# Attention score matmuls split per batch element and interleaved with masking, in a software-pipelined four-layer GNN kernel

A Trainium2 kernel in raw Bass, reviewed for correctness before it was run.

## The reference

~~~python
import numpy as np
import jax
import jax.numpy as jnp
def _softmax(x, axis=-1):
    return jax.nn.softmax(x, axis=axis)
def _gelu(x):
    return jax.nn.gelu(x, approximate=True)
def _silu(x):
    return jax.nn.silu(x)
def _sigmoid(x):
    return jax.nn.sigmoid(x)
def _layernorm(x, axis=-1, eps=1e-05):
    m = jnp.mean(x, axis=axis, keepdims=True)
    v = jnp.var(x, axis=axis, keepdims=True)
    return (x - m) / jnp.sqrt(v + eps)
def _scatter_add(tgt, idx, src, axis=0):
    return tgt.at[idx].add(src)
def _segment_sum(src, seg, n):
    return jax.ops.segment_sum(src, seg, n)
kernel_name = 'mk_adj_resnorm_d4_adj_r2_bdc6b2'
def setup_inputs(seed: int=0):
    np.random.seed(seed)
    _w = jnp.asarray
    def _rec_inputs():
        import jax
        import jax.numpy as jnp
        _gk = jax.random.key(seed)
        x = -0.001547 + 1.001 * jax.random.normal(jax.random.fold_in(_gk, 1), (128, 128, 256), jnp.float32)
        _a = jax.random.bernoulli(jax.random.fold_in(_gk, 2), 0.125, (128, 128))
        _a = jnp.logical_or(_a, jnp.swapaxes(_a, -1, -2))
        _a = jnp.logical_or(_a, jnp.eye(128, dtype=bool))
        _af = _a.astype(jnp.float32)
        _af = _af * jax.random.uniform(jax.random.fold_in(_gk, 3), (128, 128), jnp.float32, 0.05, 0.237401)
        adj = _af
        return (x, adj)
    x, adj = _rec_inputs()
    def _L0_gnn_setup():
        import jax, jax.numpy as jnp
        import numpy as np
        key = jax.random.key(seed)
        k1, k2, k3, k4 = jax.random.split(key, 4)
        B, D, N = (4, 128, 256)
        scale = 1.0 / np.sqrt(2 * D)
        x = jax.random.normal(k1, (B, D, N), dtype=jnp.float32)
        W1 = jax.random.normal(k2, (D, D), dtype=jnp.float32) * scale
        W2 = jax.random.normal(k3, (D, D), dtype=jnp.float32) * scale
        b = jax.random.normal(k4, (D,), dtype=jnp.float32) * scale
        return {'x': x, 'W1': W1, 'W2': W2, 'b': b}
    _L0_gnn_all = _L0_gnn_setup()
    _L0_gnn_in = {k: v for k, v in _L0_gnn_all.items() if k in ('b',)}
    del _L0_gnn_all
    def _L1_gnn_setup():
        import jax, jax.numpy as jnp
        import numpy as np
        B, N, D, O = (8, 2048, 256, 256)
        key = jax.random.key(seed)
        k1, k2, k3, k4 = jax.random.split(key, 4)
        x = jax.random.normal(k1, (B, N, D), dtype=jnp.float32)
        adj = jax.random.uniform(k2, (N, N), dtype=jnp.float32)
        weight = jax.random.normal(k3, (D, O), dtype=jnp.float32) * 0.02
        bias = jax.random.normal(k4, (O,), dtype=jnp.float32) * 0.02
        return {'x': x, 'adj': adj, 'weight': weight, 'bias': bias}
    _L1_gnn_all = _L1_gnn_setup()
    _L1_gnn_in = {k: v for k, v in _L1_gnn_all.items() if k in ('weight', 'bias')}
    del _L1_gnn_all
    def _L2_gnn_setup():
        import jax, jax.numpy as jnp
        import numpy as np
        B, N, D, H = (16, 1025, 256, 8)
        LN_EPS = 1e-05
        def _make_mask(key, n):
            n_proto = n - 1
            adj = jax.random.bernoulli(key, 0.03, (n_proto, n_proto)).astype(jnp.float32)
            adj = jnp.clip(adj + adj.T + jnp.eye(n_proto, dtype=jnp.float32), 0.0, 1.0)
            mask = jnp.zeros((n, n), dtype=jnp.float32)
            mask = mask.at[0, :].set(1.0).at[:, 0].set(1.0)
            mask = mask.at[1:, 1:].set(adj)
            return mask
        key = jax.random.key(seed)
        ks = jax.random.split(key, 7)
        s = 1.0 / np.sqrt(D)
        return {'x': jax.random.normal(ks[0], (B, N, D), dtype=jnp.float32), 'w_qkv': jax.random.uniform(ks[1], (D, 3 * D), dtype=jnp.float32, minval=-s, maxval=s), 'w_proj': jax.random.uniform(ks[2], (D, D), dtype=jnp.float32, minval=-s, maxval=s), 'b_proj': jnp.zeros((D,), dtype=jnp.float32), 'ln_gamma': jnp.ones((D,), dtype=jnp.float32), 'ln_beta': jnp.zeros((D,), dtype=jnp.float32), 'attn_mask': _make_mask(ks[3], N)}
    _L2_gnn_all = _L2_gnn_setup()
    _L2_gnn_in = {k: v for k, v in _L2_gnn_all.items() if k in ('w_qkv', 'w_proj', 'b_proj', 'ln_gamma', 'ln_beta')}
    del _L2_gnn_all
    def _L3_gnn_setup():
        import jax, jax.numpy as jnp
        import numpy as np
        B, N, D, H = (4, 1024, 256, 8)
        HD = D // H
        key = jax.random.key(seed)
        ks = jax.random.split(key, 10)
        x = jax.random.normal(ks[0], (B, N, D), dtype=jnp.float32)
        adj = (jax.random.uniform(ks[1], (N, N)) < 0.1).astype(jnp.float32)
        s = 1.0 / np.sqrt(D)
        Wq = jax.random.normal(ks[2], (D, D), dtype=jnp.float32) * s
        Wk = jax.random.normal(ks[3], (D, D), dtype=jnp.float32) * s
        Wv = jax.random.normal(ks[4], (D, D), dtype=jnp.float32) * s
        Wo = jax.random.normal(ks[5], (D, D), dtype=jnp.float32) * s
        bq = jnp.zeros((D,), jnp.float32)
        bk = jnp.zeros((D,), jnp.float32)
        bv = jnp.zeros((D,), jnp.float32)
        bo = jnp.zeros((D,), jnp.float32)
        return {'x': x, 'adj': adj, 'Wq': Wq, 'bq': bq, 'Wk': Wk, 'bk': bk, 'Wv': Wv, 'bv': bv, 'Wo': Wo, 'bo': bo}
    _L3_gnn_all = _L3_gnn_setup()
    _L3_gnn_in = {k: v for k, v in _L3_gnn_all.items() if k in ('Wq', 'bq', 'Wk', 'bk', 'Wv', 'bv', 'Wo', 'bo')}
    del _L3_gnn_all
    return {'x': x, 'adj': adj, 'L0_gnn_b': _L0_gnn_in['b'], 'L1_gnn_weight': _L1_gnn_in['weight'], 'L1_gnn_bias': _L1_gnn_in['bias'], 'L2_gnn_w_qkv': _L2_gnn_in['w_qkv'], 'L2_gnn_w_proj': _L2_gnn_in['w_proj'], 'L2_gnn_b_proj': _L2_gnn_in['b_proj'], 'L2_gnn_ln_gamma': _L2_gnn_in['ln_gamma'], 'L2_gnn_ln_beta': _L2_gnn_in['ln_beta'], 'L3_gnn_Wq': _L3_gnn_in['Wq'], 'L3_gnn_bq': _L3_gnn_in['bq'], 'L3_gnn_Wk': _L3_gnn_in['Wk'], 'L3_gnn_bk': _L3_gnn_in['bk'], 'L3_gnn_Wv': _L3_gnn_in['Wv'], 'L3_gnn_bv': _L3_gnn_in['bv'], 'L3_gnn_Wo': _L3_gnn_in['Wo'], 'L3_gnn_bo': _L3_gnn_in['bo']}
def reference(x, adj, L0_gnn_b, L1_gnn_weight, L1_gnn_bias, L2_gnn_w_qkv, L2_gnn_w_proj, L2_gnn_b_proj, L2_gnn_ln_gamma, L2_gnn_ln_beta, L3_gnn_Wq, L3_gnn_bq, L3_gnn_Wk, L3_gnn_bk, L3_gnn_Wv, L3_gnn_bv, L3_gnn_Wo, L3_gnn_bo):
    import jax
    import jax.numpy as jnp
    def _L0_gnn_ref(x, W1, W2, b):
        import jax, jax.numpy as jnp
        import numpy as np
        A = jnp.einsum('od,bdn->bon', W1, x)
        C = jnp.einsum('od,bdn->bon', W2, x) + b[None, :, None]
        pre = A[:, :, None, :] + (C - A)[:, :, :, None]
        out = jnp.max(jax.nn.relu(pre), axis=-1)
        return out
    def _L1_gnn_ref(x, adj, weight, bias):
        import jax, jax.numpy as jnp
        import numpy as np
        B, N, D, O = (8, 2048, 256, 256)
        y = jnp.einsum('nm,bmd->bnd', adj, x)
        out = jnp.einsum('bnd,do->bno', y, weight) + bias
        return out
    def _L2_gnn_ref(x, w_qkv, w_proj, b_proj, ln_gamma, ln_beta, attn_mask):
        import jax, jax.numpy as jnp
        import numpy as np
        B, N, D, H = (16, 1025, 256, 8)
        LN_EPS = 1e-05
        def _make_mask(key, n):
            n_proto = n - 1
            adj = jax.random.bernoulli(key, 0.03, (n_proto, n_proto)).astype(jnp.float32)
            adj = jnp.clip(adj + adj.T + jnp.eye(n_proto, dtype=jnp.float32), 0.0, 1.0)
            mask = jnp.zeros((n, n), dtype=jnp.float32)
            mask = mask.at[0, :].set(1.0).at[:, 0].set(1.0)
            mask = mask.at[1:, 1:].set(adj)
            return mask
        b, n, d = x.shape
        hd = d // H
        scale = hd ** (-0.5)
        qkv = (x @ w_qkv).reshape(b, n, 3, H, hd).transpose(2, 0, 3, 1, 4)
        q, k, v = (qkv[0], qkv[1], qkv[2])
        attn = jnp.einsum('bhnd,bhmd->bhnm', q, k) * scale
        attn = jnp.where(attn_mask[None, None] == 0, -jnp.inf, attn)
        attn = jax.nn.softmax(attn, axis=-1)
        o = jnp.einsum('bhnm,bhmd->bhnd', attn, v).transpose(0, 2, 1, 3).reshape(b, n, d)
        o = o @ w_proj + b_proj
        mu = jnp.mean(o, axis=-1, keepdims=True)
        var = jnp.mean(jnp.square(o - mu), axis=-1, keepdims=True)
        ln = (o - mu) * jax.lax.rsqrt(var + LN_EPS) * ln_gamma + ln_beta
        return o + ln
    def _L3_gnn_ref(x, adj, Wq, bq, Wk, bk, Wv, bv, Wo, bo):
        import jax, jax.numpy as jnp
        import numpy as np
        B, N, D, H = (4, 1024, 256, 8)
        HD = D // H
        b, n, d = x.shape
        q = (x @ Wq + bq).reshape(b, n, H, HD)
        k = (x @ Wk + bk).reshape(b, n, H, HD)
        v = (x @ Wv + bv).reshape(b, n, H, HD)
        scores = jnp.einsum('bqhd,bkhd->bhqk', q, k) / jnp.sqrt(jnp.float32(HD))
        scores = scores + (1.0 - adj)[None, None, :, :] * -1000000000.0
        attn = jax.nn.softmax(scores, axis=-1)
        out = jnp.einsum('bhqk,bkhd->bqhd', attn, v).reshape(b, n, d)
        return out @ Wo + bo
    x = _layernorm(x + _L0_gnn_ref(x, adj, adj, L0_gnn_b), axis=-1)
    x = _layernorm(x + _L1_gnn_ref(x, adj, L1_gnn_weight, L1_gnn_bias), axis=-1)
    x = _layernorm(x + _L2_gnn_ref(x, L2_gnn_w_qkv, L2_gnn_w_proj, L2_gnn_b_proj, L2_gnn_ln_gamma, L2_gnn_ln_beta, adj), axis=-1)
    x = _layernorm(x + _L3_gnn_ref(x, adj, L3_gnn_Wq, L3_gnn_bq, L3_gnn_Wk, L3_gnn_bk, L3_gnn_Wv, L3_gnn_bv, L3_gnn_Wo, L3_gnn_bo), axis=-1)
    return x
_drawn_inputs = setup_inputs
def setup_inputs(seed=0):
    import zlib
    import numpy as np
    out = dict(_drawn_inputs(seed))
    spreads = {'L2_gnn_b_proj': (0.0, 0.1),
     'L2_gnn_ln_gamma': (1.0, 0.2),
     'L2_gnn_ln_beta': (0.0, 0.1),
     'L3_gnn_bq': (0.0, 0.1),
     'L3_gnn_bk': (0.0, 0.1),
     'L3_gnn_bv': (0.0, 0.1),
     'L3_gnn_bo': (0.0, 0.1)}
    factors = {}
    for name, (base, spread) in spreads.items():
        noise = np.random.default_rng([zlib.crc32(name.encode()), seed]).standard_normal(out[name].shape)
        drawn = base * np.exp(spread * noise) if base else spread * noise
        out[name] = jnp.asarray(drawn.astype(out[name].dtype))
    for name, factor in factors.items():
        out[name] = (out[name] * factor).astype(out[name].dtype)
    return out
~~~

## The kernel before

This version passed the check below.

~~~python
from contextlib import ExitStack
import concourse.bass as bass
from concourse import mybir
F32 = mybir.dt.float32
F32R = mybir.dt.float32r
ALU = mybir.AluOpType
ACT = mybir.ActivationFunctionType
AX_X = mybir.AxisListType.X
P = 128
PAIR = 2
HEADS = 8
NEG_BIG = -1e30
FAR = 3e38
LN_EPS = 1e-5
LAG = {"L0": 0, "L1": 1, "a": 2, "a_tail": 3, "a_out": 4, "c": 4, "c_tail": 5}
LAST_LAG = 6
USES = [
    ("yT", "L1", 0), ("pv_c", "c_tail", 1), ("xT_c", "c", 0),
    ("q_c", "c", 0), ("proj_c", "c_tail", 1), ("k_c", "c", 0), ("v_c", "c", 1),
    ("h1", "L1", 0),
    ("A0", "L0", 1), ("pv_a", "a_tail", 0), ("xT_a", "a", 1),
    ("q_a", "a", 1), ("proj_a", "a_tail", 0), ("k_a", "a", 1), ("v_a", "a", 0),
]
NAMES = [u for u, _, _ in USES]
def gnn_stack_kernel(nc, x, adj, b0, w1, b1, wqkv2, wp2, bp2, gam2, bet2,
                     wq3, bq3, wk3, bk3, wv3, bv3, wo3, bo3, out):
    B, N, D = x.shape
    HD = D // HEADS
    DC = D // P
    GROUPS = B // PAIR
    SCALE = float(HD) ** -0.5
    PERIOD = 2
    HEAD_TURNS = 4
    assert N == P and HD == 32 and DC == 2 and GROUPS % PERIOD == 0
    x_v = x.rearrange("(g b) m d -> g m b d", b=PAIR)
    out_v = out.rearrange("(g b) m d -> g m b d", b=PAIR)
    with ExitStack() as ctx:
        def sb(name, shape):
            return ctx.enter_context(nc.sbuf_tensor(name, shape, F32))
        def halves(name, shape):
            return tuple(ctx.enter_context(nc.sbuf_tensor(f"{name}_{half}", shape, F32R))
                         for half in ("upper", "lower"))
        def ps(name, shape):
            return ctx.enter_context(nc.psum_tensor(name, shape, F32))
        def sem(name):
            return ctx.enter_context(nc.semaphore(name))
        ident = sb("ident", [P, P])
        adj_sb = sb("adj_sb", [P, N])
        adjT = sb("adjT", [P, N])
        w1_sb = halves("w1", [P, DC, D])
        wqkv_sb = {L: halves(f"wqkv_{L}", [P, DC, 3 * D]) for L in "ac"}
        wo_sb = {L: halves(f"wo_{L}", [P, DC, D]) for L in "ac"}
        b0_col = sb("b0_col", [P, 1])
        bq_col = sb("bq_col", [P, DC])
        bk_col = sb("bk_col", [P, DC])
        bv_col = sb("bv_col", [P, DC])
        bv_wide = sb("bv_wide", [P, DC, P])
        b1_row = sb("b1_row", [P, D])
        bp2_row = sb("bp2_row", [P, D])
        gam_row = sb("gam_row", [P, D])
        bet_row = sb("bet_row", [P, D])
        bo_row = sb("bo_row", [P, D])
        neg_half = sb("neg_half", [P, PAIR])
        ones = sb("ones", [P, P])
        bias = {"a": sb("bias_a", [P, N]), "c": sb("bias_c", [P, N])}
        x0 = sb("x0", [P, 2, PAIR, D])
        t0 = sb("t0", [P, PAIR, D])
        mx0 = sb("mx0", [P, PAIR])
        r0 = sb("r0", [P, PAIR])
        x1 = sb("x1", [P, 2, PAIR, D])
        x1b = sb("x1b", [P, PAIR, D])
        yT = halves("yT", [P, PAIR, DC, N])
        h1 = sb("h1_sb", [P, PAIR, D])
        x2 = sb("x2", [P, 2, PAIR, D])
        x2b = sb("x2b", [P, 2, PAIR, D])
        o_sb = sb("o_sb", [P, PAIR, D])
        ox = sb("ox", [P, PAIR, D])
        w_ln = sb("w_ln", [P, PAIR, D])
        h2 = sb("h2", [P, PAIR, D])
        x3 = sb("x3", [P, 2, PAIR, D])
        x3b = sb("x3b", [P, 2, PAIR, D])
        h3 = sb("h3", [P, PAIR, D])
        out_sb = sb("out_sb", [P, 2, PAIR, D])
        xin = {"a": x2, "c": x3}
        xT, qT, kT, v, nt, E, nmax, esum, rinv = ({} for _ in range(9))
        for L in "ac":
            xT[L] = halves(f"xT_{L}", [P, DC, PAIR * N])
            qT[L] = sb(f"qT_{L}_sb", [P, DC, PAIR * N])
            kT[L] = sb(f"kT_{L}_sb", [P, DC, PAIR * N])
            v[L] = sb(f"v_{L}_sb", [P, PAIR, D])
            nt[L] = sb(f"nt_{L}_sb", [P, PAIR, HEADS, N])
            E[L] = sb(f"E_{L}_sb", [P, PAIR, HEADS, N])
            nmax[L] = sb(f"nmax_{L}", [P, PAIR, HEADS])
            esum[L] = sb(f"esum_{L}", [P, PAIR, HEADS])
            rinv[L] = sb(f"rinv_{L}", [P, PAIR, HEADS])
        pT = [sb(f"pT_sb{c}", [P, 4, N]) for c in range(2)]
        oT = halves("oT", [P, PAIR, DC, N])
        SPLIT = {"xT_a": xT["a"], "xT_c": xT["c"], "yT": yT, "pv_a": oT, "pv_c": oT}
        gate = sb("gate", [P, 1])
        gate_m = sb("gate_m", [P, 4])
        NORMS = ("n0", "n1", "ni", "no", "nc")
        st = {n: sb(f"st_{n}", [P, PAIR, 6]) for n in NORMS}
        mv = {n: sb(f"mv_{n}", [P, PAIR, 2]) for n in NORMS}
        ve = {n: sb(f"ve_{n}", [P, PAIR]) for n in NORMS}
        rstd = {n: sb(f"rstd_{n}", [P, PAIR]) for n in NORMS}
        S = ps("S", [P, 4, 512])
        PT = [ps(f"PT{c}", [P, 4, N]) for c in range(2)]
        GB = [ps(f"GB{k}", [P, 512]) for k in range(2)]
        s_w = sem("weights_loaded")
        s_ident = sem("ident_made")
        s_ones = sem("ones_made")
        s_setup = sem("setup_vector")
        s_adjT = sem("adjT_done")
        s_adjTc = sem("adjT_copied")
        s_bvwo = sem("bvwo_done")
        s_ready = sem("constants_ready")
        x_loaded = [sem(f"x_loaded{p}") for p in range(2)]
        stored = [sem(f"stored{p}") for p in range(2)]
        done = {u: sem(f"{u}_done") for u in NAMES}
        drained = {u: sem(f"{u}_drained") for u in NAMES}
        upper_made = {u: sem(f"{u}_upper") for u in SPLIT}
        s_wcopied = sem("weight_upper")
        s_wsplit = sem("weight_split")
        s_whole = [sem(f"weight_loaded{n}") for n in range(7)]
        r0_made = sem("r0_made")
        mx0_made = sem("mx0_made")
        t0_made = sem("t0_made")
        x1_made = sem("x1_made")
        x1b_made = sem("x1b_made")
        x2_made = sem("x2_made")
        x2b_made = sem("x2b_made")
        ox_made = sem("ox_made")
        w_made = sem("w_made")
        h2_made = sem("h2_made")
        x3_made = sem("x3_made")
        x3b_made = sem("x3b_made")
        out_made = sem("out_made")
        xin_made = {"a": x2_made, "c": x3_made}
        s_done = {L: sem(f"scores_{L}_done") for L in "ac"}
        masked, exped, inverted, normed, pT_done, pT_copied = ({} for _ in range(6))
        for L in "ac":
            masked[L] = sem(f"masked_{L}")
            exped[L] = sem(f"exped_{L}")
            inverted[L] = sem(f"inverted_{L}")
            normed[L] = sem(f"normed_{L}")
            pT_done[L] = [sem(f"pT_{L}_done{c}") for c in range(2)]
            pT_copied[L] = [sem(f"pT_{L}_copied{c}") for c in range(2)]
        stats_made = {n: sem(f"stats_{n}") for n in NORMS}
        aggr_made = {n: sem(f"aggr_{n}") for n in NORMS}
        var_made = {n: sem(f"var_{n}") for n in NORMS}
        rstd_made = {n: sem(f"rstd_{n}") for n in NORMS}
        def runs(stage, rep):
            return 0 <= rep - LAG[stage] < GROUPS
        def engine_program(eng, body):
            for i in range(PERIOD * HEAD_TURNS):
                body(i, i)
            with eng.Fori(HEAD_TURNS, GROUPS // PERIOD) as turn:
                for p in range(PERIOD):
                    body(turn * PERIOD + p, PERIOD * HEAD_TURNS + p)
            for i in range(GROUPS, GROUPS + LAST_LAG):
                body(i, i)
        def bank(use):
            return GB[USES[NAMES.index(use)][2]]
        def wait_bank(pe, use, i, rep):
            n = rep * len(USES) + NAMES.index(use)
            for m in range(n - 1, -1, -1):
                before, stage, k = USES[m % len(USES)]
                then = m // len(USES)
                if k == USES[NAMES.index(use)][2] and runs(stage, then):
                    pe.wait_ge(drained[before], i - (rep - then) - LAG[stage] + 1)
                    return
        block = ctx.enter_context(nc.Block())
        def columns(pair, n):
            return tuple(w[:, :, n * D:(n + 1) * D] for w in pair)
        def staged(tile, at, n):
            flat = tile[:, :, :, :].rearrange("p b h n -> p (b h n)")
            return flat[:, at:at + DC * n].rearrange("p (c n) -> p c n", c=DC)
        W = DC * D
        wo3_sb = staged(E["a"], W, D)
        SPLIT_WEIGHTS = [
            (wo3, wo3_sb, wo_sb["c"]), (w1, staged(nt["c"], 0, D), w1_sb),
            (wqkv2, staged(nt["a"], 0, 3 * D), wqkv_sb["a"]), (wp2, staged(nt["c"], W, D), wo_sb["a"]),
            (wq3, staged(nt["c"], 2 * W, D), columns(wqkv_sb["c"], 0)),
            (wk3, staged(nt["c"], 3 * W, D), columns(wqkv_sb["c"], 1)),
            (wv3, staged(E["a"], 0, D), columns(wqkv_sb["c"], 2)),
        ]
        @block.sync
        def _(sp):
            sp.dma_start(adj_sb[:, :], adj).then_inc(s_w, 16)
            for (src, whole, _), loaded in zip(SPLIT_WEIGHTS, s_whole):
                sp.dma_start(whole, src.rearrange("(c p) n -> p c n", p=P)).then_inc(loaded, 16)
            sp.dma_start(b0_col[:, :], b0.rearrange("(p o) -> p o", o=1)).then_inc(s_w, 16)
            for dst, src in ((bq_col, bq3), (bk_col, bk3), (bv_col, bv3)):
                for c in range(DC):
                    sp.dma_start(dst[:, c:c + 1],
                                 src[c * P:(c + 1) * P].rearrange("(p o) -> p o", o=1)).then_inc(s_w, 16)
            for dst, src in ((b1_row, b1), (bp2_row, bp2), (gam_row, gam2), (bet_row, bet2), (bo_row, bo3)):
                sp.dma_start(dst[:, :], src.rearrange("(o n) -> o n", o=1).to_broadcast([P, D])).then_inc(s_w, 16)
            def body(i, rep):
                p = rep % 2
                if runs("L0", rep):
                    g = i
                    if rep >= 2:
                        sp.wait_ge(t0_made, 2 * (g - 1))
                    sp.dma_start(x0[:, p, :, :], x_v[g]).then_inc(x_loaded[p], 16)
                if 0 <= rep - LAST_LAG < GROUPS:
                    g = i - LAST_LAG
                    sp.wait_ge(out_made, 2 * (g + 1))
                    q = (rep - LAST_LAG) % 2
                    sp.dma_start(out_v[g], out_sb[:, q, :, :]).then_inc(stored[q], 16)
            engine_program(sp, body)
            for p in range(2):
                sp.wait_ge(stored[p], 16 * GROUPS // 2)
        N_WEIGHT_DMAS = 1 + 1 + 3 * DC + 5
        @block.tensor
        def _(pe):
            pe.wait_ge(s_ident, 2)
            pe.wait_ge(s_w, 16 * N_WEIGHT_DMAS)
            pe.transpose(GB[0][:, 0:P], adj_sb[:, :], ident[:, :]).then_inc(s_adjT, 1)
            pe.wait_ge(s_setup, DC)
            pe.wait_ge(s_whole[0], 16)
            for c in range(DC):
                last = pe.matmul(GB[1][:, 0:D], bv_wide[:, c, :], wo3_sb[:, c, :],
                                 start=(c == 0), stop=(c == DC - 1))
            last.then_inc(s_bvwo, 1)
            pe.wait_ge(s_adjTc, 1)
            pe.wait_ge(s_ready, 1)
            def transpose_input(L, i, rep):
                if not runs(L, rep):
                    return
                g, p = i - LAG[L], (rep - LAG[L]) % 2
                o = bank(f"xT_{L}")
                wait_bank(pe, f"xT_{L}", i, rep)
                pe.wait_ge(xin_made[L], 2 * (g + 1))
                for c in range(DC):
                    for b in range(PAIR):
                        n = c * PAIR + b
                        last = pe.transpose(o[:, n * N:(n + 1) * N], xin[L][:, p, b, c * P:(c + 1) * P],
                                            ident[:, :])
                last.then_inc(done[f"xT_{L}"], 1)
            def queries(L, i, rep):
                project_T("q", 0, L, i, rep)
            def keys(L, i, rep):
                project_T("k", 1, L, i, rep)
            def project_T(what, n, L, i, rep):
                if not runs(L, rep):
                    return
                w = columns(wqkv_sb[L], n)
                o = bank(f"{what}_{L}")
                wait_bank(pe, f"{what}_{L}", i, rep)
                g = i - LAG[L]
                pe.wait_ge(upper_made[f"xT_{L}"], g + 1)
                for m in range(DC):
                    for part, (s, x) in enumerate(((0, 0), (1, 0), (0, 1))):
                        if m == 0 and part == 2:
                            pe.wait_ge(drained[f"xT_{L}"], g + 1)
                        for c in range(DC):
                            last = pe.matmul(o[:, m * PAIR * N:(m + 1) * PAIR * N],
                                             w[s][:, c, m * P:(m + 1) * P], xT[L][x][:, c, :],
                                             start=(part == 0 and c == 0), stop=(part == 2 and c == DC - 1))
                last.then_inc(done[f"{what}_{L}"], 1)
            def rows_product(o, data, w, lower, value):
                for b in range(PAIR):
                    for part, (x, s) in enumerate(((0, 0), (0, 1), (1, 0))):
                        if b == 0 and part == 2:
                            pe.wait_ge(lower, value)
                        for c in range(DC):
                            last = pe.matmul(o[:, b * D:(b + 1) * D], data(x, b, c), w[s][:, c, :],
                                             start=(part == 0 and c == 0), stop=(part == 2 and c == DC - 1))
                return last
            def project_v(L, i, rep):
                if not runs(L, rep):
                    return
                wait_bank(pe, f"v_{L}", i, rep)
                rows_product(bank(f"v_{L}"), lambda x, b, c: xT[L][x][:, c, b * N:(b + 1) * N],
                             columns(wqkv_sb[L], 2), drained[f"xT_{L}"],
                             i - LAG[L] + 1).then_inc(done[f"v_{L}"], 1)
            def scores(L, i, rep):
                if not runs(L, rep):
                    return
                g = i - LAG[L]
                pe.wait_ge(drained[f"q_{L}"], g + 1)
                pe.wait_ge(drained[f"k_{L}"], g + 1)
                M, back = ("c", 0) if L == "a" else ("a", 1)
                if runs(M, rep - back):
                    pe.wait_ge(masked[M], 2 * (i - back - LAG[M] + 1))
                elif rep - LAG[L] >= 1:
                    pe.wait_ge(masked[L], 2 * g)
                for b in range(PAIR):
                    for c in range(DC):
                        for r in range(4):
                            rows = slice(32 * r, 32 * r + 32)
                            n = (b * DC + c) * N
                            last = pe.matmul(S[:, r, n:n + N], qT[L][rows, c, b * N:(b + 1) * N],
                                             kT[L][rows, c, b * N:(b + 1) * N], start=True, stop=True)
                last.then_inc(s_done[L], 1)
            def turn(L, b, c, i, rep):
                stage = f"{L}_tail"
                if not runs(stage, rep):
                    return
                g = i - LAG[stage]
                pe.wait_ge(normed[L], 2 * g + b + 1)
                M, back = ("c", 0) if L == "a" else ("a", 1)
                if b == 1:
                    pe.wait_ge(pT_copied[L][c], 2 * g + 1)
                elif runs(f"{M}_tail", rep - back):
                    pe.wait_ge(pT_copied[M][c], 2 * (i - back - LAG[f"{M}_tail"] + 1))
                elif rep - LAG[stage] >= 1:
                    pe.wait_ge(pT_copied[L][c], 2 * g)
                for r in range(4):
                    last = pe.transpose(PT[c][:, r, :], E[L][:, b, r * DC + c, :], ident[:, :])
                last.then_inc(pT_done[L][c], 1)
            def values(L, b, c, i, rep):
                stage = f"{L}_tail"
                if not runs(stage, rep):
                    return
                g = i - LAG[stage]
                if (b, c) == (0, 0):
                    wait_bank(pe, f"pv_{L}", i, rep)
                    pe.wait_ge(drained[f"v_{L}"], g + 1)
                pe.wait_ge(pT_copied[L][c], 2 * g + b + 1)
                o = bank(f"pv_{L}")
                for r in range(4):
                    h = 4 * c + r
                    n = (b * DC + c) * N
                    last = pe.matmul(o[32 * r:32 * r + 32, n:n + N], v[L][:, b, h * HD:(h + 1) * HD],
                                     pT[c][:, r, :], start=True, stop=True)
                if (b, c) == (PAIR - 1, DC - 1):
                    last.then_inc(done[f"pv_{L}"], 1)
            def project_out(L, i, rep):
                stage = f"{L}_tail"
                if not runs(stage, rep):
                    return
                g = i - LAG[stage]
                wait_bank(pe, f"proj_{L}", i, rep)
                pe.wait_ge(upper_made[f"pv_{L}"], g + 1)
                rows_product(bank(f"proj_{L}"), lambda x, b, c: oT[x][:, b, c, :], wo_sb[L],
                             drained[f"pv_{L}"], g + 1).then_inc(done[f"proj_{L}"], 1)
            def l1_neighbours(i, rep):
                if not runs("L1", rep):
                    return
                g, p = i - LAG["L1"], (rep - LAG["L1"]) % 2
                o = bank("yT")
                wait_bank(pe, "yT", i, rep)
                pe.wait_ge(x1_made, 2 * (g + 1))
                for b in range(PAIR):
                    for c in range(DC):
                        n = b * DC + c
                        last = pe.matmul(o[:, n * N:(n + 1) * N], x1[:, p, b, c * P:(c + 1) * P], adjT[:, :],
                                         start=True, stop=True)
                last.then_inc(done["yT"], 1)
            def l1_weight(i, rep):
                if not runs("L1", rep):
                    return
                g = i - LAG["L1"]
                wait_bank(pe, "h1", i, rep)
                pe.wait_ge(upper_made["yT"], g + 1)
                rows_product(bank("h1"), lambda x, b, c: yT[x][:, b, c, :], w1_sb,
                             drained["yT"], g + 1).then_inc(done["h1"], 1)
            def l0_product(i, rep):
                if not runs("L0", rep):
                    return
                p = rep % 2
                o = bank("A0")
                wait_bank(pe, "A0", i, rep)
                loads = (i - p) // 2 + 1 if isinstance(i, int) else None
                pe.wait_ge(x_loaded[p], 16 * loads if loads is not None else (i - p) * 8 + 16)
                pe.matmul(o[:, :], adjT[:, :], x0[:, p, :, :], start=True, stop=True).then_inc(done["A0"], 1)
            def body(i, rep):
                for L, filler in (("c", l1_neighbours), ("a", l0_product)):
                    turn(L, 0, 0, i, rep)
                    turn(L, 0, 1, i, rep)
                    filler(i, rep)
                    values(L, 0, 0, i, rep)
                    turn(L, 1, 0, i, rep)
                    values(L, 0, 1, i, rep)
                    turn(L, 1, 1, i, rep)
                    transpose_input(L, i, rep)
                    values(L, 1, 0, i, rep)
                    values(L, 1, 1, i, rep)
                    queries(L, i, rep)
                    project_out(L, i, rep)
                    keys(L, i, rep)
                    project_v(L, i, rep)
                    if L == "c":
                        l1_weight(i, rep)
                    scores(L, i, rep)
            engine_program(pe, body)
        @block.scalar
        def _(act):
            for (_, whole, dst), loaded in zip(SPLIT_WEIGHTS, s_whole):
                act.wait_ge(loaded, 16)
                act.copy(dst[0][:, :, :], whole).then_inc(s_wcopied, 1)
            act.wait_ge(s_ready, 1)
            def upper_half(use, stage, i, rep):
                if not runs(stage, rep):
                    return
                g = i - LAG[stage]
                act.wait_ge(done[use], g + 1)
                dst = SPLIT[use][0]
                act.copy(dst[:, :, :] if len(dst.shape) == 3 else dst[:, :, :, :],
                         bank(use)[:, :]).then_inc(upper_made[use], 1)
            def drain_k(L, i, rep):
                if not runs(L, rep):
                    return
                g = i - LAG[L]
                o = bank(f"k_{L}")
                act.wait_ge(done[f"k_{L}"], g + 1)
                if L == "a":
                    act.copy(kT[L][:, :, :], o[:, :]).then_inc(drained["k_a"], 1)
                else:
                    for c in range(DC):
                        last = act.activation(kT[L][:, c, :], o[:, c * PAIR * N:(c + 1) * PAIR * N],
                                              ACT.Identity, bias=bk_col[:, c:c + 1])
                    last.then_inc(drained["k_c"], 1)
            def exps(L, b, stage, i, rep):
                if not runs(stage, rep):
                    return
                g = i - LAG[stage]
                act.wait_ge(masked[L], 2 * g + b + 1)
                if rep - LAG[stage] >= 1:
                    for c in range(2):
                        act.wait_ge(pT_done[L][c], 2 * (g - 1) + b + 1)
                    act.wait_ge(inverted[L], 2 * (g - 1) + b + 1)
                for h in range(HEADS):
                    last = act.activation(E[L][:, b, h, :], nt[L][:, b, h, :], ACT.Exp, scale=-1.0,
                                          bias=nmax[L][:, b, h:h + 1], accum_out=esum[L][:, b, h:h + 1])
                last.then_inc(exped[L], 1)
            def drain_pT(L, b, c, i, rep):
                stage = f"{L}_tail"
                if not runs(stage, rep):
                    return
                g = i - LAG[stage]
                act.wait_ge(pT_done[L][c], 2 * g + b + 1)
                act.copy(pT[c][:, :, :], PT[c][:, :, :]).then_inc(pT_copied[L][c], 1)
            def add_r0(i, rep):
                if not runs("L0", rep):
                    return
                p = rep % 2
                act.wait_ge(r0_made, i + 1)
                if rep >= 1:
                    act.wait_ge(x1_made, 2 * i)
                for b in range(PAIR):
                    act.activation(t0[:, b, :], x0[:, p, b, :], ACT.Identity,
                                   bias=r0[:, b:b + 1]).then_inc(t0_made, 1)
            def body(i, rep):
                for L in "ca":
                    drain_pT(L, 0, 0, i, rep)
                    drain_pT(L, 0, 1, i, rep)
                    if L == "c":
                        upper_half("yT", "L1", i, rep)
                    drain_pT(L, 1, 0, i, rep)
                    drain_pT(L, 1, 1, i, rep)
                    upper_half(f"xT_{L}", L, i, rep)
                    upper_half(f"pv_{L}", f"{L}_tail", i, rep)
                    if L == "a":
                        add_r0(i, rep)
                    M, stage = ("a", "a_tail") if L == "c" else ("c", "c")
                    exps(M, 0, stage, i, rep)
                    drain_k(L, i, rep)
                    exps(M, 1, stage, i, rep)
            engine_program(act, body)
        @block.vector
        def _(dve):
            dve.memset(neg_half[:, :], -0.5)
            dve.memset(ones[:, :], 1.0).then_inc(s_ones, 1)
            dve.wait_ge(s_ones, 1)
            dve.wait_ge(s_w, 16 * N_WEIGHT_DMAS)
            for c in range(DC):
                dve.tensor_scalar(bv_wide[:, c, :], ones[:, :], bv_col[:, c:c + 1], None,
                                  ALU.mult).then_inc(s_setup, 1)
            dve.tensor_scalar(bias["a"][:, :], adj_sb[:, :], 0.0, NEG_BIG, ALU.is_equal,
                              ALU.mult).then_inc(s_setup, 1)
            dve.tensor_scalar(bias["c"][:, :], adj_sb[:, :], -1.0, 1.0, ALU.mult, ALU.add).then_inc(s_setup, 1)
            dve.wait_ge(s_setup, DC + 2)
            dve.tensor_scalar(bias["c"][:, :], bias["c"][:, :], -1e9, None, ALU.mult).then_inc(s_setup, 1)
            for n, (_, whole, dst) in enumerate(SPLIT_WEIGHTS):
                dve.wait_ge(s_wcopied, n + 1)
                dve.wait_ge(s_whole[n], 16)
                dve.tensor_tensor(dst[1][:, :, :], whole,
                                  dst[0][:, :, :].bitcast(F32), ALU.subtract).then_inc(s_wsplit, 1)
            dve.wait_ge(s_adjT, 1)
            dve.tensor_copy(adjT[:, :], GB[0][:, 0:P]).then_inc(s_adjTc, 1)
            dve.wait_ge(s_bvwo, 1)
            dve.tensor_tensor(bo_row[:, :], GB[1][:, 0:D], bo_row[:, :], ALU.add).then_inc(s_setup, 1)
            dve.wait_ge(s_setup, DC + 4)
            dve.wait_ge(s_adjTc, 1)
            dve.wait_ge(s_wsplit, len(SPLIT_WEIGHTS))
            dve.memset(mx0[:, :], 0.0).then_inc(s_ready, 1)
            dve.wait_ge(s_ready, 1)
            def statistics(norm, src, g):
                for b in range(PAIR):
                    dve.bn_stats(st[norm][:, b, :], src[:, b, :]).then_inc(stats_made[norm], 1)
                dve.wait_ge(stats_made[norm], 2 * (g + 1))
                dve.memset(gate[:, :], 0.0)
                for b in range(PAIR):
                    dve.bn_aggr(mv[norm][:, b, :], st[norm][:, b, :]).then_inc(aggr_made[norm], 1)
                dve.wait_ge(aggr_made[norm], 2 * (g + 1))
                dve.tensor_scalar(ve[norm][:, :], mv[norm][:, :, 1], LN_EPS, None,
                                  ALU.add).then_inc(var_made[norm], 1)
            def normalise(norm, dst, src, g, made):
                dve.wait_ge(rstd_made[norm], g + 1)
                for b in range(PAIR):
                    dve.tensor_scalar(dst[:, b, :], src[:, b, :], mv[norm][:, b, 0:1], rstd[norm][:, b:b + 1],
                                      ALU.subtract, ALU.mult).then_inc(made, 1)
            def lower_half(use, stage, i, rep):
                if not runs(stage, rep):
                    return
                g = i - LAG[stage]
                dve.wait_ge(upper_made[use], g + 1)
                upper, lower = SPLIT[use]
                every = (slice(None),) * len(upper.shape)
                dve.tensor_tensor(lower[every], bank(use)[:, :], upper[every].bitcast(F32),
                                  ALU.subtract).then_inc(drained[use], 1)
            def drain_q(L, i, rep):
                if not runs(L, rep):
                    return
                g = i - LAG[L]
                o = bank(f"q_{L}")
                dve.wait_ge(done[f"q_{L}"], g + 1)
                if L == "a":
                    dve.tensor_scalar(qT[L][:, :, :], o[:, :], SCALE, None, ALU.mult).then_inc(drained["q_a"], 1)
                else:
                    for c in range(DC):
                        last = dve.tensor_scalar(qT[L][:, c, :], o[:, c * PAIR * N:(c + 1) * PAIR * N],
                                                 bq_col[:, c:c + 1], SCALE, ALU.add, ALU.mult)
                    last.then_inc(drained["q_c"], 1)
            def drain_v(L, i, rep):
                if not runs(L, rep):
                    return
                g = i - LAG[L]
                dve.wait_ge(done[f"v_{L}"], g + 1)
                dve.tensor_copy(v[L][:, :, :], bank(f"v_{L}")[:, :]).then_inc(drained[f"v_{L}"], 1)
            def mask(L, b, stage, i, rep):
                if not runs(stage, rep):
                    return
                g = i - LAG[stage]
                dve.wait_ge(s_done[L], g + 1)
                if rep - LAG[stage] >= 1:
                    dve.wait_ge(exped[L], 2 * (g - 1) + b + 1)
                at = "ac".index(L) * PAIR + b
                dve.memset(gate_m[:, at:at + 1], 0.0)
                for r in range(4):
                    for c in range(DC):
                        h, n = r * DC + c, (b * DC + c) * N
                        last = dve.tensor_tensor_reduce(nt[L][:, b, h, :], S[:, r, n:n + N], bias[L][:, :],
                                                        -1.0, FAR, ALU.add, ALU.min, nmax[L][:, b, h:h + 1])
                last.then_inc(masked[L], 1)
            def invert(L, b, stage, i, rep):
                if not runs(stage, rep):
                    return
                g = i - LAG[stage]
                dve.wait_ge(exped[L], 2 * g + b + 1)
                if rep - LAG[stage] >= 1:
                    dve.wait_ge(normed[L], 2 * (g - 1) + b + 1)
                dve.reciprocal(rinv[L][:, b, :], esum[L][:, b, :]).then_inc(inverted[L], 1)
            def l3_residual(i, rep):
                if not runs("c_tail", rep):
                    return
                g, p = i - LAG["c_tail"], (rep - LAG["c_tail"]) % 2
                dve.wait_ge(done["proj_c"], g + 1)
                dve.wait_ge(x3b_made, g + 1)
                if rep - LAG["c_tail"] >= 1:
                    dve.wait_ge(out_made, 2 * g)
                dve.tensor_tensor(h3[:, :, :], bank("proj_c")[:, :], x3b[:, p, :, :],
                                  ALU.add).then_inc(drained["proj_c"], 1)
                dve.wait_ge(drained["proj_c"], g + 1)
                statistics("nc", h3, g)
            def l3_out(i, rep):
                if not runs("c_tail", rep):
                    return
                g, p = i - LAG["c_tail"], (rep - LAG["c_tail"]) % 2
                if rep - LAG["c_tail"] >= 2:
                    dve.wait_ge(stored[p], (g - p) * 8)
                normalise("nc", out_sb[:, p, :, :], h3, g, out_made)
            def l1_residual(i, rep):
                if not runs("L1", rep):
                    return
                g = i - LAG["L1"]
                dve.wait_ge(done["h1"], g + 1)
                dve.wait_ge(x1b_made, g + 1)
                if rep - LAG["L1"] >= 1:
                    dve.wait_ge(x2_made, 2 * g)
                dve.tensor_tensor(h1[:, :, :], bank("h1")[:, :], x1b[:, :, :],
                                  ALU.add).then_inc(drained["h1"], 1)
                dve.wait_ge(drained["h1"], g + 1)
                statistics("n1", h1, g)
            def l1_out(i, rep):
                if not runs("L1", rep):
                    return
                g, p = i - LAG["L1"], (rep - LAG["L1"]) % 2
                if rep - LAG["L1"] >= 2:
                    dve.wait_ge(done["xT_a"], g - 1)
                    dve.wait_ge(x2b_made, g - 1)
                normalise("n1", x2[:, p, :, :], h1, g, x2_made)
            def l0_max(i, rep):
                if not runs("L0", rep):
                    return
                dve.wait_ge(done["A0"], i + 1)
                if rep >= 1:
                    dve.wait_ge(r0_made, i)
                dve.tensor_reduce(mx0[:, :], bank("A0")[:, :].rearrange("p (b n) -> p b n", b=PAIR),
                                  AX_X, ALU.max).then_inc(drained["A0"], 1)
                dve.wait_ge(drained["A0"], i + 1)
                if rep >= 1:
                    dve.wait_ge(t0_made, 2 * i)
                dve.tensor_scalar(r0[:, :], mx0[:, :], b0_col[:, 0:1], 0.0, ALU.add,
                                  ALU.max).then_inc(r0_made, 1)
            def l0_statistics(i, rep):
                if not runs("L0", rep):
                    return
                dve.wait_ge(t0_made, 2 * (i + 1))
                statistics("n0", t0, i)
            def l0_out(i, rep):
                if not runs("L0", rep):
                    return
                p = rep % 2
                if rep >= 2:
                    dve.wait_ge(done["yT"], i - 1)
                    dve.wait_ge(x1b_made, i - 1)
                normalise("n0", x1[:, p, :, :], t0, i, x1_made)
            def l2_bias(i, rep):
                if not runs("a_tail", rep):
                    return
                g = i - LAG["a_tail"]
                dve.wait_ge(done["proj_a"], g + 1)
                if rep - LAG["a_tail"] >= 1:
                    dve.wait_ge(w_made, 2 * g)
                    dve.wait_ge(ox_made, g)
                dve.tensor_tensor(o_sb[:, :, :],
                                  bank("proj_a")[:, :].rearrange("p (b n) -> p b n", b=PAIR),
                                  bp2_row[:, :].unsqueeze(1).to_broadcast([P, PAIR, D]),
                                  ALU.add).then_inc(drained["proj_a"], 1)
                dve.wait_ge(drained["proj_a"], g + 1)
                statistics("ni", o_sb, g)
            def l2_scale(i, rep):
                if not runs("a_tail", rep):
                    return
                g = i - LAG["a_tail"]
                dve.wait_ge(aggr_made["ni"], 2 * (g + 1))
                if rep - LAG["a_tail"] >= 1:
                    dve.wait_ge(h2_made, 2 * g)
                for b in range(PAIR):
                    dve.scalar_tensor_tensor(out=w_ln[:, b, :], in0=o_sb[:, b, :], scalar=mv["ni"][:, b, 0:1],
                                             in1=gam_row[:, :], op0=ALU.subtract,
                                             op1=ALU.mult).then_inc(w_made, 1)
            def l2_sum(i, rep):
                if not runs("a_out", rep):
                    return
                g = i - LAG["a_out"]
                dve.wait_ge(w_made, 2 * (g + 1))
                dve.wait_ge(rstd_made["ni"], g + 1)
                dve.wait_ge(ox_made, g + 1)
                if rep - LAG["a_out"] >= 1:
                    dve.wait_ge(x3_made, 2 * g)
                for b in range(PAIR):
                    dve.scalar_tensor_tensor(out=h2[:, b, :], in0=w_ln[:, b, :], scalar=rstd["ni"][:, b:b + 1],
                                             in1=ox[:, b, :], op0=ALU.mult, op1=ALU.add).then_inc(h2_made, 1)
                dve.wait_ge(h2_made, 2 * (g + 1))
                statistics("no", h2, g)
            def l2_out(i, rep):
                if not runs("a_out", rep):
                    return
                g, p = i - LAG["a_out"], (rep - LAG["a_out"]) % 2
                if rep - LAG["a_out"] >= 2:
                    dve.wait_ge(done["xT_c"], g - 1)
                    dve.wait_ge(x3b_made, g - 1)
                normalise("no", x3[:, p, :, :], h2, g, x3_made)
            def body(i, rep):
                mask("a", 0, "a_tail", i, rep)
                l2_sum(i, rep)
                mask("a", 1, "a_tail", i, rep)
                l2_out(i, rep)
                lower_half("yT", "L1", i, rep)
                lower_half("xT_c", "c", i, rep)
                lower_half("pv_c", "c_tail", i, rep)
                drain_q("c", i, rep)
                l3_residual(i, rep)
                invert("a", 0, "a_tail", i, rep)
                drain_v("c", i, rep)
                l1_residual(i, rep)
                l3_out(i, rep)
                invert("a", 1, "a_tail", i, rep)
                l1_out(i, rep)
                mask("c", 0, "c", i, rep)
                l0_max(i, rep)
                mask("c", 1, "c", i, rep)
                lower_half("xT_a", "a", i, rep)
                lower_half("pv_a", "a_tail", i, rep)
                drain_q("a", i, rep)
                l0_statistics(i, rep)
                l2_bias(i, rep)
                l0_out(i, rep)
                invert("c", 0, "c", i, rep)
                l2_scale(i, rep)
                drain_v("a", i, rep)
                invert("c", 1, "c", i, rep)
            engine_program(dve, body)
        @block.gpsimd
        def _(pool):
            pool.memset(ident[:, :], 0.0).then_inc(s_ident, 1)
            pool.wait_ge(s_ident, 1)
            pool.affine_select(out=ident[:, :], in_=ident[:, :], compare_op=ALU.not_equal, fill=1.0,
                               base=0, pattern=[[-1, P]], channel_multiplier=1).then_inc(s_ident, 1)
            pool.wait_ge(s_ready, 1)
            def normalise(L, b, stage, i, rep):
                if not runs(stage, rep):
                    return
                pool.wait_ge(inverted[L], 2 * (i - LAG[stage]) + b + 1)
                pool.tensor_tensor(E[L][:, b, :, :], E[L][:, b, :, :],
                                   rinv[L][:, b, :].unsqueeze(2).to_broadcast([P, HEADS, N]),
                                   ALU.mult).then_inc(normed[L], 1)
            def add_row(dst, src, row):
                return pool.tensor_tensor(dst, src, row[:, :].unsqueeze(1).to_broadcast([P, PAIR, D]), ALU.add)
            def power(norm, stage, i, rep):
                if not runs(stage, rep):
                    return
                g = i - LAG[stage]
                pool.wait_ge(var_made[norm], g + 1)
                pool.tensor_tensor(rstd[norm][:, :], ve[norm][:, :], neg_half[:, :],
                                   ALU.pow).then_inc(rstd_made[norm], 1)
            def add_b1(i, rep):
                if not runs("L1", rep):
                    return
                g, p = i - LAG["L1"], (rep - LAG["L1"]) % 2
                pool.wait_ge(x1_made, 2 * (g + 1))
                if rep - LAG["L1"] >= 1:
                    pool.wait_ge(drained["h1"], g)
                add_row(x1b[:, :, :], x1[:, p, :, :], b1_row).then_inc(x1b_made, 1)
            def add_beta(i, rep):
                if not runs("a", rep):
                    return
                g, p = i - LAG["a"], (rep - LAG["a"]) % 2
                pool.wait_ge(x2_made, 2 * (g + 1))
                if rep - LAG["a"] >= 2:
                    pool.wait_ge(ox_made, g - 1)
                add_row(x2b[:, p, :, :], x2[:, p, :, :], bet_row).then_inc(x2b_made, 1)
            def add_bo(i, rep):
                if not runs("c", rep):
                    return
                g, p = i - LAG["c"], (rep - LAG["c"]) % 2
                pool.wait_ge(x3_made, 2 * (g + 1))
                if rep - LAG["c"] >= 2:
                    pool.wait_ge(drained["proj_c"], g - 1)
                add_row(x3b[:, p, :, :], x3[:, p, :, :], bo_row).then_inc(x3b_made, 1)
            def add_o(i, rep):
                if not runs("a_tail", rep):
                    return
                g, p = i - LAG["a_tail"], (rep - LAG["a_tail"]) % 2
                pool.wait_ge(drained["proj_a"], g + 1)
                pool.wait_ge(x2b_made, g + 1)
                if rep - LAG["a_tail"] >= 1:
                    pool.wait_ge(h2_made, 2 * g)
                pool.tensor_tensor(ox[:, :, :], o_sb[:, :, :], x2b[:, p, :, :], ALU.add).then_inc(ox_made, 1)
            def body(i, rep):
                power("no", "a_out", i, rep)
                add_b1(i, rep)
                add_bo(i, rep)
                add_beta(i, rep)
                power("nc", "c_tail", i, rep)
                normalise("a", 0, "a_tail", i, rep)
                power("n1", "L1", i, rep)
                normalise("a", 1, "a_tail", i, rep)
                power("n0", "L0", i, rep)
                normalise("c", 0, "c", i, rep)
                power("ni", "a_tail", i, rep)
                add_o(i, rep)
                normalise("c", 1, "c", i, rep)
            engine_program(pool, body)
_INS = ['x', 'adj', 'L0_gnn_b', 'L1_gnn_weight', 'L1_gnn_bias', 'L2_gnn_w_qkv', 'L2_gnn_w_proj',
        'L2_gnn_b_proj', 'L2_gnn_ln_gamma', 'L2_gnn_ln_beta', 'L3_gnn_Wq', 'L3_gnn_bq', 'L3_gnn_Wk',
        'L3_gnn_bk', 'L3_gnn_Wv', 'L3_gnn_bv', 'L3_gnn_Wo', 'L3_gnn_bo']
def kernel(**inputs):
    import numpy as _np
    import concourse.bacc as _bacc
    from concourse import mybir as _mybir
    from concourse.bass_utils import run_bass_kernel_spmd as _run
    nc = _bacc.Bacc("TRN2", target_bir_lowering=False, num_devices=1)
    arrays, args = {}, []
    for name in _INS:
        a = _np.ascontiguousarray(inputs[name])
        arrays[f"in_{name}_dram"] = a
        args.append(nc.dram_tensor(f"in_{name}_dram", a.shape, _mybir.dt.from_np(a.dtype), kind="ExternalInput").ap())
    shape = inputs['x'].shape
    args.append(nc.dram_tensor("out_0_dram", shape, _mybir.dt.float32, kind="ExternalOutput").ap())
    gnn_stack_kernel(nc, *args)
    r = _run(nc, [arrays], core_ids=[0])
    return r.results[0]["out_0_dram"]
~~~

## The change

The score matmuls of both attention layers are issued one batch element at a time instead of as a pair, so the mask of element 0 can start before element 1's scores exist. Element 1's scores move into the following half of the PE body, ahead of `queries`. `s_done` counts two per group, and each mask waits for its own half. The VectorE order moves `mask(…, 1, …)` just in front of `drain_q`, so the drains that PE needs are no longer held up by the second mask.

~~~diff
--- before.py
+++ after.py
@@ -274,26 +274,27 @@
                 wait_bank(pe, f"v_{L}", i, rep)
                 rows_product(bank(f"v_{L}"), lambda x, b, c: xT[L][x][:, c, b * N:(b + 1) * N],
                              columns(wqkv_sb[L], 2), drained[f"xT_{L}"],
                              i - LAG[L] + 1).then_inc(done[f"v_{L}"], 1)
-            def scores(L, i, rep):
-                if not runs(L, rep):
-                    return
-                g = i - LAG[L]
-                pe.wait_ge(drained[f"q_{L}"], g + 1)
-                pe.wait_ge(drained[f"k_{L}"], g + 1)
-                M, back = ("c", 0) if L == "a" else ("a", 1)
-                if runs(M, rep - back):
-                    pe.wait_ge(masked[M], 2 * (i - back - LAG[M] + 1))
-                elif rep - LAG[L] >= 1:
-                    pe.wait_ge(masked[L], 2 * g)
-                for b in range(PAIR):
-                    for c in range(DC):
-                        for r in range(4):
-                            rows = slice(32 * r, 32 * r + 32)
-                            n = (b * DC + c) * N
-                            last = pe.matmul(S[:, r, n:n + N], qT[L][rows, c, b * N:(b + 1) * N],
-                                             kT[L][rows, c, b * N:(b + 1) * N], start=True, stop=True)
+            def scores(L, b, stage, i, rep):
+                if not runs(stage, rep):
+                    return
+                g = i - LAG[stage]
+                if b == 0:
+                    pe.wait_ge(drained[f"q_{L}"], g + 1)
+                    pe.wait_ge(drained[f"k_{L}"], g + 1)
+                M, other, back = {("a", 0): ("c", "c", 0), ("a", 1): ("c", "c", 1),
+                                  ("c", 0): ("a", "a_tail", 0), ("c", 1): ("a", "a_tail", 0)}[L, b]
+                if runs(other, rep - back):
+                    pe.wait_ge(masked[M], 2 * (i - back - LAG[other]) + b + 1)
+                elif rep - LAG[stage] >= 1:
+                    pe.wait_ge(masked[L], 2 * (g - 1) + b + 1)
+                for c in range(DC):
+                    for r in range(4):
+                        rows = slice(32 * r, 32 * r + 32)
+                        n = (b * DC + c) * N
+                        last = pe.matmul(S[:, r, n:n + N], qT[L][rows, c, b * N:(b + 1) * N],
+                                         kT[L][rows, c, b * N:(b + 1) * N], start=True, stop=True)
                 last.then_inc(s_done[L], 1)
             def turn(L, b, c, i, rep):
                 stage = f"{L}_tail"
                 if not runs(stage, rep):
@@ -377,15 +378,17 @@
                     turn(L, 1, 1, i, rep)
                     transpose_input(L, i, rep)
                     values(L, 1, 0, i, rep)
                     values(L, 1, 1, i, rep)
+                    M, stage = ("a", "a_tail") if L == "c" else ("c", "c")
+                    scores(M, 1, stage, i, rep)
                     queries(L, i, rep)
                     project_out(L, i, rep)
                     keys(L, i, rep)
                     project_v(L, i, rep)
                     if L == "c":
                         l1_weight(i, rep)
-                    scores(L, i, rep)
+                    scores(L, 0, L, i, rep)
             engine_program(pe, body)
         @block.scalar
         def _(act):
             for (_, whole, dst), loaded in zip(SPLIT_WEIGHTS, s_whole):
@@ -534,9 +537,9 @@
             def mask(L, b, stage, i, rep):
                 if not runs(stage, rep):
                     return
                 g = i - LAG[stage]
-                dve.wait_ge(s_done[L], g + 1)
+                dve.wait_ge(s_done[L], 2 * g + b + 1)
                 if rep - LAG[stage] >= 1:
                     dve.wait_ge(exped[L], 2 * (g - 1) + b + 1)
                 at = "ac".index(L) * PAIR + b
                 dve.memset(gate_m[:, at:at + 1], 0.0)
@@ -668,13 +671,13 @@
                 normalise("no", x3[:, p, :, :], h2, g, x3_made)
             def body(i, rep):
                 mask("a", 0, "a_tail", i, rep)
                 l2_sum(i, rep)
-                mask("a", 1, "a_tail", i, rep)
+                lower_half("yT", "L1", i, rep)
                 l2_out(i, rep)
-                lower_half("yT", "L1", i, rep)
                 lower_half("xT_c", "c", i, rep)
                 lower_half("pv_c", "c_tail", i, rep)
+                mask("a", 1, "a_tail", i, rep)
                 drain_q("c", i, rep)
                 l3_residual(i, rep)
                 invert("a", 0, "a_tail", i, rep)
                 drain_v("c", i, rep)
@@ -683,11 +686,11 @@
                 invert("a", 1, "a_tail", i, rep)
                 l1_out(i, rep)
                 mask("c", 0, "c", i, rep)
                 l0_max(i, rep)
-                mask("c", 1, "c", i, rep)
                 lower_half("xT_a", "a", i, rep)
                 lower_half("pv_a", "a_tail", i, rep)
+                mask("c", 1, "c", i, rep)
                 drain_q("a", i, rep)
                 l0_statistics(i, rep)
                 l2_bias(i, rep)
                 l0_out(i, rep)
~~~

## The check

The check is the build for the chip, then a run in the instruction-level simulator with its race detector on. The run must end, and the outputs must be finite and agree with the reference within bounds. The ways it can end:

A. it passes
B. a data race: two accesses to the same memory (SBUF, PSUM or DRAM) that nothing orders, a PSUM bank conflict among them
C. a semaphore race: a wait that different increments can meet, or an increment or clear that is not ordered with a wait and can change what the wait sees
D. deadlock or hang: instructions wait on each other for ever, whether the build finds the cycle, the simulator stops, or the run times out
E. NaN or inf turns up in an output or on the way
F. wrong values: finite, but they differ from the reference by more than the check allows
G. a read of memory that was never written or still holds another tile's data, or an access out of bounds
H. the build refuses the kernel: no space, an operand or instruction that the hardware rules do not allow, or a check of the builder such as low-precision accumulation
I. the chip stops the program with an error

## The review, before the run

**S banks, the main risk.** `S` is `[P, 4, 512]`, so head row `r` owns one 2 KiB bank. With `n = (b * DC + c) * N`, element 0 uses columns 0–255 and element 1 uses columns 256–511 of the same four banks. Both matmul and mask cover all 128 partitions. The Trainium skill's PSUM page says a TensorE write and a VectorE read of one bank and quadrant collide even at disjoint columns. The new waits protect only columns: `masked[M]` with `+ b + 1` concerns the same half. Each pair of halves therefore needs some other ordering.

1. `scores(L, 0)` against the other layer's `mask(…, 1)`. The matmuls wait on `drained["q_…"]`, and VectorE now runs that mask before `drain_q`. This also holds at rep 3, where `drained["q_a"] >= 2` follows `mask("a", 1)`. Safe.

2. `scores("a", 1, "a_tail")` against `mask("a", 0, "a_tail")` in the same body.
   - The explicit wait is on `masked["c"]` from the previous body, which says nothing about `mask("a", 0)`.
   - In steady state, `transpose_input("c")` earlier on PE waits for `x3_made`. `l2_out` makes it in the same VectorE body, after `mask("a", 0)`. Safe for reps 4–66.
   - At rep 3, `a_tail` runs (3 − 3 = 0) but `c` does not (3 − 4 < 0), so `transpose_input("c")` returns early.
   - `runs("c", 2)` is false and `rep - LAG[stage]` is 0, so `scores` emits no wait at all.
   - The only PE work before it in this body is `l1_neighbours`. That waits on `drained["v_a"] >= 1` and `x1_made >= 6`, both from VectorE body 2.
   - `mask("a", 0)` starts at `s_done["a"] >= 1` and runs eight short reductions over banks 0–3, roughly 2 µs. PE needs about 1–2 µs for four fp32 matmuls and then writes banks 0–3. Nothing orders the two, and they should overlap in time.

3. `scores("c", 1)` against `mask("c", 0)`.
   - In steady state, `wait_bank` for `xT_a` waits on `drained["A0"] >= i + 1`, which `l0_max` increments after `mask("c", 0)`. Safe while L0 and `a` run.
   - From rep 64 L0 is off, and the search falls back to `drained["v_c"]`, which precedes `mask("c", 0)`.
   - At rep 67 `a` and `a_tail` are off too. `scores("c", 1)` then directly follows `scores("c", 0)`, with only an old `masked["c"]` wait.

**Semaphore counts.** `s_done[L]` gains two per group, and the masks wait for `2 * g + b + 1`. PE issues b=0 then b=1 for every group, with `runs` stages matching: `a` then `a_tail` one body later, and `c` twice in one body. Counts agree.

**Deadlock.** `mask("a", 1)` needs PE to pass `transpose_input("c")` and `values("c", …)`. Those need `drained["yT"]`, `x3_made`, `drained["k_a"]` and ScalarE copies. `lower_half("yT")` and `l2_out` now precede the mask, and `queries("c")` needs only `lower_half("xT_c")`, also earlier. The `a` half mirrors this: `l0_max` and the ScalarE upper halves come before `mask("c", 1)`. No cycle found.

**qT/kT reuse.** `scores(L, 1)` reads them later than before. The next `drain_q` and `drain_k` wait on `done[…]` of matmuls that PE issues afterwards. Safe. The b=1 call skips the `drained` waits, but its b=0 call already made them on PE.

**nt, nmax, E.** The `exped`, `inverted` and `pT_done` waits are unchanged and per half. Safe.

**PSUM bits and row tiles.** Every score matmul is a single `start=True, stop=True`, so clearing bits harms no accumulation. Row tile `r` still writes only bank `r`. Safe.

**Shapes and numerics.** Same operands, same arithmetic, no new allocation.

**Least trust:** the fill and drain reps, where the incidental orderings through `x3_made` and `drained["A0"]` disappear. Rep 3 comes first.

Chances: A 13, B 77, C 2, D 3, E 1, F 1, G 1, H 1, I 1.

Forecast: B

## The result

The version failed with a data race.

~~~text
PsumBankConflict: PSUM bank conflict (core 0): PE WRITE(S) and the earlier DVE READ(S) both use PSUM bank 0, partitions 0-31, and nothing orders them: the earlier instruction is DVE instruction #74 and engine PE is only synchronized with DVE instructions through #70. Two engines may not access one 2048-byte PSUM bank within the same 32-partition quadrant at the same time, reads included and whether or not their bytes overlap (here partitions 0-127 on DVE and 0-127 on PE): the bank is one single-ported RAM per partition and the hardware does not arbitrate. On trn2 the NEFF runs to completion and NRT reports TRAINIUM_NC_ERROR_TYPE_PSUM_COLLISION (NRT_EXEC_COMPLETED_WITH_ERR, code 1004), a colliding read can return corrupted data and a colliding Activation or DVE write is mostly dropped; measured for every pairing of a PE write, an Activation read or write and a DVE read or write in one block, clean across quadrants and across banks. Order the two with a semaphore wait, or put them on different banks. (neuron-cc's scheduler fences such pairs, in a pass concourse does not run; Tile serializes the accesses to each PSUM bank.)
Prior Instruction I-4102 : DVE TENSOR_TENSOR_REDUCE_ADD_MIN out=[dt.float32@nt_a_sb_set+128:[[2048, 128], [1, 128]], dt.float32@nmax_a_set+1:[[16, 128], [1, 1]]] in=[dt.float32@S_set+128:[[2048, 128], [1, 128]], dt.float32@bias_a_set:[[128, 128], [1, 128]], 300000000000000000000000000000000000000, -1] isa_opcode=174 verify=True op_name=TENSOR_TENSOR_REDUCE_ADD_MIN rd1_en=True subdim=0 shape=CustomDveShape.TTSS imm2=0.0 row=1 perf_max=0 stateful=False 
Current Instruction I-281 :  PE Matmult out=[dt.float32@S_set+256:[[2048, 128], [1, 128]]] in=[dt.float32@kT_a_sb_set+128:[[512, 32], [1, 128]], dt.float32@qT_a_sb_set+128:[[512, 32], [1, 128]]] start_tensor_calc=True stop_tensor_calc=True tile_size=(32, 128) tile_position=(0, 0) 
~~~

## Why

**Which instructions collide.** `S` is `[P, 4, 512]` in F32, so each `r` is one 2048-byte bank. Columns follow from `n = (b * DC + c) * N`.

- The prior instruction reads `S_set+128` and writes `nt_a_sb_set+128`, which means r = 0, c = 1, b = 0. It is the second reduction of `mask("a", 0, …)`.
- The current instruction writes `S_set+256` from columns starting at 128 of `kT_a` and `qT_a`, which means r = 0, c = 0, b = 1. It is the first matmul of `scores("a", 1, "a_tail", …)`.

The columns are disjoint. The bank and the partitions are the same.

**Why nothing orders them.** The old `scores` waited for both masks of the previous occupant and then wrote both elements in one call. No write could therefore fall between the two masks of one group. The new code splits the call, and its wait `pe.wait_ge(masked[M], 2 * (i - back - LAG[other]) + b + 1)` asks only for masks of the other layer. No line of `scores` makes element 1's matmuls wait for element 0's mask of the same layer.

From rep 4 to rep 66 an unrelated wait hides this for layer a. `transpose_input("c")` waits on `xin_made`, that is `x3_made`. `l2_out` raises it in the same VectorE body, after `mask("a", 0)`.

At rep 3, `a_tail` runs (3 − 3 = 0) but `c` does not (3 − 4 < 0).

- `transpose_input("c")` returns at once.
- `runs("c", 2)` is false and `rep - LAG[stage]` is 0, so `scores` issues no wait.
- The latest point of VectorE's program that PE has waited for comes from `wait_bank(pe, "yT", …)`, which asks for `drained["v_a"]` ≥ 1.

**The count.** VectorE issues 17 instructions in setup, 10 in rep 0, 20 in rep 1 and 23 in rep 2, which is 70. The last of these is `drain_v("a")`. This matches "only synchronized with DVE instructions through #70" and places the next instructions in rep 3. Counted by source lines, the second reduction would be #73, while the tool says #74. The source does not explain the difference of one.

**Other reps.** By reading, layer c has the same gap at reps 64 to 67. L0 is off there, so `wait_bank` for `xT_a` falls back to `drained["v_c"]`, which precedes `mask("c", 0)`. The `x2_made` wait precedes it too, and from rep 66 `transpose_input("a")` does not run at all. No run reached these reps.

**Smallest repair (not run).** No repair is shown. In `scores`, after the existing waits, add for b == 1:

`pe.wait_ge(masked[L], 2 * g + 1)`

`masked[L]` rises by one per mask, element 0 first, so 2g + 1 means that `mask(L, 0)` of this group has finished. The wait orders the two bank accesses themselves, so it cures the fault and does not merely silence the check. It covers rep 3 for layer a and reps 64 to 67 for layer c.

In the steady state it adds nothing, because the incidental waits already imply it. It should make no cycle: of PE's work, `mask(L, 0)` needs only `scores(L, 0)` and other work that PE issues before `scores(L, 1)`.

**Lines that are not the cause.** The new `s_done` arithmetic is consistent. The moved `mask(…, 1, …)` calls still precede `drain_q`, and that order protects `scores(L, 0)` against the other layer's second mask.

**Not settled.** The run stopped at its first conflict. It does not show the layer c reps, nor whether the repaired version passes.

## On a chip

It can do harm on the chip. The Trainium skill's PSUM page reports that a TensorE write meeting a VectorE read in one bank and quadrant raises `PSUM_COLLISION` (status 1004), even at disjoint columns, and that colliding reads mostly return wrong data; here that would corrupt masked scores or row maxima. Whether the two accesses really overlap at rep 3 depends on timing, which was not run on a chip.

## The review in hindsight

The review was right in letter, place and rep. The deciding step was to treat a bank, not a column range, as the thing to order: "The new waits protect only columns". It then asked for each pair of halves which other wait supplied the order.

Item 2 found that layer a leans on `x3_made` through `transpose_input("c")`. It then went to the first rep where that stage is off and counted the conditions: `runs("c", 2)` false, `rep - LAG[stage]` 0. It also named `drained["v_a"] >= 1` as one of the two waits that PE makes on VectorE before it in that body, which agrees with the tool's #70.

The microsecond estimates in item 2 are given without a derivation and were not needed, since the missing order alone settles it. The reps given in item 3 for layer c remain a reading that no run reached.

## What to carry to other kernels

When a PSUM producer is split into halves that share a bank and quadrant, waits by half are not enough. The write of one half must also be ordered with the other engine's read of the other half, because bank and quadrant count, not columns. In a software pipeline, check each such order again in the fill and drain reps, where a stage that supplied it by accident may not run. Put the wait on the very pair that shares the bank.
